# A change to a kernel

A Trainium2 kernel in raw Bass. Each change is traced through the code before it is run; then its result is given, and at the end why.

## The kernel

This version passes the check below. Parts that the changes do not touch are left out, as marked.

~~~python
import concourse.bass as bass
from concourse import mybir
from contextlib import ExitStack
FP32 = mybir.dt.float32
U8 = mybir.dt.uint8
ALU = mybir.AluOpType
ACT = mybir.ActivationFunctionType
AX = mybir.AxisListType
P = 128
EPS = 1e-5
def mamba_pass(nc, x, x_t, c_dram, w_u, w_res, w_conv, b_conv, w_x, w_dt, a_log, d_skip, w_out, ident_d, x1):
    NB, T, DM = x.shape
    DI = w_u.shape[2]
    NS = a_log.shape[2]
    KT = DM // P
    ND = DI // P
    TT = T // P
    TAPS = w_conv.shape[2]
    TP = TAPS - 1
    DTR = 32
    B0, C0 = DTR + 1, DTR + 1 + NS
    NU = NS // 2
    NC = NU // 2
    H = P // 2
# ... lines 25 to 30 stand in the diff
    MERGES = 3
    SUMS = (4, 5, 7)
    FREED_BY_MERGE = {0: 0, 1: 0, 2: 1, 3: 1, 6: 2}
    NEEDS_MERGE = {4: 1, 5: 1, 7: 2}
    NSUM = len(SUMS)
    BANK_A, BANK_B = 6, 7
    ctx = ExitStack()
    with ctx:
        def sb(name, shape, dt=FP32):
            return ctx.enter_context(nc.sbuf_tensor("mamba_" + name, shape, dt))
        def sem(name):
            return ctx.enter_context(nc.semaphore(name))
        wu = [sb(f"wu{i}", [P, KT, P]) for i in range(2)]
        wres = [sb(f"wres{i}", [P, KT, P]) for i in range(2)]
        wout = sb("wout", [P, ND, DM])
        wx = sb("wx", [P, ND, P])
        wdt = sb("wdt", [P, ND, P])
        wcv = sb("wcv", [P, ND, TAPS])
        bcv = sb("bcv", [P, ND])
        a_neg = sb("a_neg", [P, ND, NS])
        dsk = sb("dsk", [P, ND])
        ident = sb("ident", [P, P])
        eye2 = sb("eye2", [P, H])
        small = sb("small", [P, 8])
        eps, tick, rstd = small[:, 0:1], small[:, 1:2], small[:, 4:4 + TT]
        xt = [sb(f"xt{i}", [P, KT, T]) for i in range(2)]
        u = [sb(f"u{i}", [P, ND, T]) for i in range(2)]
        gate = [sb(f"gate{i}", [P, T]) for i in range(2)]
        delta = sb("delta", [P, ND, T])
        diag_b = sb("diag_b", [P, NU, TT, H, 2])
# ... lines 61 to 67 left out
        xres = sb("xres", [P, TT, DM])
        st6 = sb("st6", [P, TT, 6])
        mv = sb("mv", [P, TT, 2])
# ... lines 71 to 80 left out
        taps = sem("taps")
        u_ready = sem("u_ready")
        x_proj = sem("x_proj")
        xdbl_ready = sem("xdbl_ready")
        bt_proj = sem("bt_proj")
        bcol_ready = sem("bcol_ready")
        diag_ready = sem("diag_ready")
        c_stored = sem("c_stored")
        c_loaded = [sem(f"c_loaded{p}") for p in range(NC)]
        dt_proj = sem("dt_proj")
        delta_ready = sem("delta_ready")
        r_proj = sem("r_proj")
        r_taken = sem("r_taken")
        v_ready = sem("v_ready")
        vt_proj = sem("vt_proj")
        vt_ready = sem("vt_ready")
        da_ready = sem("da_ready")
        dbu_ready = sem("dbu_ready")
        scanned = sem("scanned")
        c_done = sem("c_done")
        merged = [sem(f"merged{p}") for p in range(MERGES)]
        summed = sem("summed")
        yt_ready = sem("yt_ready")
        y_back = sem("y_back")
        y_taken = sem("y_taken")
        yg_ready = sem("yg_ready")
        x_loaded = sem("x_loaded")
        o1_proj, o2_proj = sem("o1_proj"), sem("o2_proj")
        z1_done, z2_done = sem("z1_done"), sem("z2_done")
# ... lines 110 to 115 stand in the diff
        rest_loads = [(wx[:], w_x), (wdt[:], w_dt.rearrange("d p q -> p d q")), (dsk[:], d_skip), (wout[:], w_out)]
        def in_blocks(row):
            return row.rearrange("p (i b t) -> p i b t", i=2, b=TT)
        def y_bank(g):
            return 4 + g % 2
        def dt_bank(b, d):
            if d >= EARLY:
                return y_bank(d)
            if b == 0:
                return d
            return (BANK_A, BANK_B, y_bank(5), y_bank(4))[d]
        block = ctx.enter_context(nc.Block())
        @block.sync
        def _(sp):
            def load_wu(n):
                if n >= 2:
                    sp.wait_ge(u_proj, n - 1)
                j = n % ND
                sp.dma_start(wu[n % 2][:], w_u[:, :, j * P:(j + 1) * P]).then_inc(wu_loaded[n % 2], 16)
            def load_wres(g):
                if g >= 2:
                    sp.wait_ge(r_proj, g - 1)
                sp.dma_start(wres[g % 2][:], w_res[g % ND]).then_inc(wres_loaded[g % 2], 16)
            def load_xt(b):
                if b >= 2:
                    sp.wait_ge(r_proj, (b - 1) * ND)
                sp.dma_start(xt[b % 2][:], x_t[b]).then_inc(xt_loaded[b % 2], 16)
            def store_c(b):
                sp.wait_ge(xdbl_ready, b + 1)
# ... lines 145 to 148 left out
            def load_c(b, p):
                if b >= 1:
                    sp.wait_ge(c_done, (b * ND - 1) * NU + 2 * p + 2)
# ... lines 152 to 156 left out
            def store(b, tb):
                sp.wait_ge(normed, b * TT + tb + 1)
                sp.dma_start(x1[b, tb * P:(tb + 1) * P, :], xres[:, tb, :]).then_inc(stored, 16)
            def load_x(b):
                if b >= 1:
                    sp.wait_ge(stored, 16 * TT * b)
                for tb in range(TT):
                    sp.dma_start(xres[:, tb, :], x[b, tb * P:(tb + 1) * P, :]).then_inc(x_loaded, 16)
            for dst, src in first_loads:
                sp.dma_start(dst[:], src).then_inc(w_loaded, 16)
            load_wu(0)
            load_xt(0)
            load_wu(1)
            for dst, src in rest_loads:
                sp.dma_start(dst, src).then_inc(w_rest_loaded, 16)
            for g in range(2):
                load_wres(g)
            load_xt(1)
            for n in range(2, ND):
                load_wu(n)
            store_c(0)
            for p in range(NC):
                load_c(0, p)
            for n in range(ND, ND + 2):
                load_wu(n)
            for b in range(NB):
                feeds = b + 1 < NB
                for d in range(ND):
                    g = b * ND + d
                    n = (b + 1) * ND + 2 * d
                    if d == ND - 1 and feeds:
                        load_c(b + 1, 0)
                    if feeds and d < 4:
# ... lines 190 to 203 stand in the diff
                    if d == ND - 1 and feeds:
                        for p in range(1, NC):
                            load_c(b + 1, p)
            for tb in range(TT):
                store(NB - 1, tb)
            sp.wait_ge(stored, 16 * TT * NB)
        @block.tensor
        def _(pe):
            def u_product(n, bank, kts):
                b, j = n // ND, n % ND
                if kts[0] == 0:
                    pe.wait_ge(xt_loaded[b % 2], 16 * (b // 2 + 1))
                    pe.wait_ge(wu_loaded[n % 2], 16 * (n // 2 + 1))
                    if b == 0:
                        if j >= 4:
                            pe.wait_ge(taps, TP * (n - 3))
                    elif j > 0:
                        pe.wait_ge(taps, TP * n)
                    elif b >= 2:
                        pe.wait_ge(z1_done, (b - 2) * TT + 3)
                for kt in kts:
                    m = nc.tensor.matmul(ps[:, bank, :], wu[n % 2][:, kt, :], xt[b % 2][:, kt, :], start=(kt == 0),
                                         stop=(kt == KT - 1))
                if kts[-1] == KT - 1:
                    m.then_inc(u_proj, 1)
            def x_product(b, js):
                if js[0] == 0:
                    pe.wait_ge(taps, TP * (b * ND + ND))
                for j in js:
                    pe.wait_ge(u_ready, b * ND + j + 1)
                    m = nc.tensor.matmul(ps[:, BANK_A, :], wx[:, j, :], u[b % 2][:, j, :], start=(j == 0),
                                         stop=(j == ND - 1))
                if js[-1] == ND - 1:
                    m.then_inc(x_proj, 1)
            def b_columns(b):
                pe.wait_ge(xdbl_ready, b + 1)
                for tb in range(TT):
                    for i in range(2):
                        t0 = (i * TT + tb) * H
                        m = nc.tensor.matmul(ps[i * H:(i + 1) * H, BANK_A, tb * P:tb * P + NS], xdbl[:, t0:t0 + H],
                                             ident[:, B0:B0 + NS], start=True, stop=True, tile_position=(0, i * H))
                m.then_inc(bt_proj, 1)
            def dt_product(b, d):
                if d >= EARLY:
                    if d == 4:
# ... lines 249 to 256 stand in the diff
                    elif d == 1:
                        pe.wait_ge(r_taken, (b - 1) * ND + 6)
                    elif d == 2:
                        pe.wait_ge(vt_ready, (b - 1) * ND + 7)
                    else:
                        pe.wait_ge(y_taken, (b - 1) * ND + 5)
                nc.tensor.matmul(ps[:, dt_bank(b, d), :], wdt[:, d, :], xdbl[:], start=True,
                                 stop=True).then_inc(dt_proj, 1)
            def res_product(g, kts):
                b, d = g // ND, g % ND
                if kts[0] == 0:
                    pe.wait_ge(wres_loaded[g % 2], 16 * (g // 2 + 1))
                    if d == 0:
                        if b >= 1:
                            pe.wait_ge(z1_done, b * TT)
                    elif d == 6 and b + 1 < NB:
                        pe.wait_ge(delta_ready, (b + 1) * ND + 2)
                    elif d == 7:
                        pe.wait_ge(z1_done, b * TT + 2)
                    else:
                        pe.wait_ge(r_taken, g)
                for kt in kts:
                    m = nc.tensor.matmul(ps[:, BANK_B, :], wres[g % 2][:, kt, :], xt[b % 2][:, kt, :], start=(kt == 0),
                                         stop=(kt == KT - 1))
                if kts[-1] == KT - 1:
                    m.then_inc(r_proj, 1)
            def v_transposes(g):
# ... lines 284 to 293 stand in the diff
                for tb in range(TT):
                    m = nc.tensor.transpose(ps[:, y_bank(g - 1), tb * P:(tb + 1) * P],
                                            v[:, tb].rearrange("p i t -> p (i t)"), ident[:])
                m.then_inc(vt_proj, 1)
            def b_products(q):
                g, k = q // NU, q % NU
                s = q % 2
                if k == 0:
                    pe.wait_ge(vt_ready, g + 1)
                if g % ND == 0:
                    pe.wait_ge(diag_ready, (g // ND) * NU + k + 1)
                if q >= 2:
                    pe.wait_ge(scanned, q - 1)
                for tb in range(TT):
                    for i in range(2):
                        m = nc.tensor.matmul(ps[:, 2 * s + i, tb * P:(tb + 1) * P],
                                             v_t[g % 2][i * H:(i + 1) * H, tb * P:(tb + 1) * P],
                                             diag_b[i * H:(i + 1) * H, k, tb].rearrange("p t n -> p (t n)"),
                                             start=True, stop=True, tile_position=(i * H, 0))
                m.then_inc(dbu_ready, 1)
            def state_sum(g, k):
                b, d = g // ND, g % ND
                if k == SUMS[0]:
                    if g + 1 < NG:
# ... lines 318 to 327 stand in the diff
                r = (g * NU + k) % NR
                for i in range(2):
                    for tb in range(TT):
                        m = nc.tensor.matmul(ps[:, y_bank(g), tb * P:(tb + 1) * P],
                                             ring[:, r, i, tb * P:(tb + 1) * P], ident[:], is_transpose=True,
                                             start=(k == SUMS[0] and i == 0 and tb == 0),
                                             stop=(k == SUMS[-1] and i == 1 and tb == TT - 1), skip_group_check=True)
                m.then_inc(summed, 1)
            def y_transposes(g):
                pe.wait_ge(yt_ready, g + 1)
                for tb in range(TT):
                    m = nc.tensor.transpose(ps[:, y_bank(g), tb * P:(tb + 1) * P], y_t[:, tb * P:(tb + 1) * P],
                                            ident[:])
                m.then_inc(y_back, 1)
            def out_first(b, tb, ds):
                bank = BANK_A if tb % 2 == 0 else BANK_B
                if ds[0] == 0:
                    if tb == 0:
                        if b + 1 < NB:
                            pe.wait_ge(delta_ready, (b + 1) * ND + 1)
                        else:
                            pe.wait_ge(z1_done, (b - 1) * TT + 3)
                    elif tb == 2:
                        pe.wait_ge(z1_done, b * TT + 1)
                    else:
                        pe.wait_ge(r_taken, b * ND + 7 + tb // 2)
                for d in ds:
                    pe.wait_ge(yg_ready, b * ND + d + 1)
                    m = nc.tensor.matmul(ps[:, bank, :], u[b % 2][:, d, tb * P:(tb + 1) * P], wout[:, d, :],
                                         start=(d == 0), stop=(d == MOST[tb] - 1))
                if ds[-1] == MOST[tb] - 1:
                    m.then_inc(o1_proj, 1)
            def out_second(b, tb, bank):
                for d in range(MOST[tb], ND):
                    pe.wait_ge(yg_ready, b * ND + d + 1)
                    m = nc.tensor.matmul(ps[:, bank, :], u[b % 2][:, d, tb * P:(tb + 1) * P], wout[:, d, :],
                                         start=(d == MOST[tb]), stop=(d == ND - 1))
                m.then_inc(o2_proj, 1)
            def step(b, d, k):
                g = b * ND + d
                q = g * NU + k
                feeds, back = b + 1 < NB, b >= 1
                if q + 1 < TOTAL:
# ... lines 371 to 376 left out
                if feeds and d < 4:
                    n = (b + 1) * ND + 2 * d
                    if k < 2:
                        u_product(n, BANK_A, [2 * k, 2 * k + 1])
                    if k in (4, 5):
                        u_product(n + 1, BANK_A, [2 * k - 8, 2 * k - 7])
                if k == 2:
                    res_product(g, [0, 1])
                if k == (6 if d < 5 else 4):
                    res_product(g, [2, 3])
                if feeds and d == 4:
                    if k in (1, 2):
                        x_product(b + 1, [2 * k - 2, 2 * k - 1])
                    if k in (4, 5):
                        x_product(b + 1, [2 * k - 4, 2 * k - 3])
                    if k == 7:
                        b_columns(b + 1)
                if d >= MOST[0] + 1:
                    tb = 2 * (d - MOST[0] - 1)
                    if k < 2:
                        out_first(b, tb, [2 * k, 2 * k + 1] if tb else [[0, 1], [2]][k])
                    if k in (4, 5):
                        out_first(b, tb, [k if tb else k - 1])
                    if k == 6:
                        out_first(b, tb + 1, [0, 1, 2])
                    if k == 7:
                        out_first(b, tb + 1, list(range(3, MOST[tb + 1])))
                if k == 4 and g >= 1:
                    y_transposes(g - 1)
# ... lines 406 to 412 stand in the diff
                        dt_product(b + 1, e)
                if back and (d, k) == (0, 7):
                    pe.wait_ge(vt_ready, g + 2)
                    out_second(b - 1, 0, y_bank(g))
# ... lines 417 to 428 stand in the diff
            pe.wait_ge(w_rest_loaded, 16 * len(rest_loads))
            x_product(0, range(ND))
            pe.wait_ge(xdbl_ready, 1)
            for d in range(EARLY):
                dt_product(0, d)
            b_columns(0)
            v_transposes(0)
            pe.wait_ge(delta_ready, EARLY)
            b_products(0)
            for b in range(NB):
                for d in range(ND):
                    for k in range(NU):
                        step(b, d, k)
            for k in SUMS:
                state_sum(NG - 1, k)
            y_transposes(NG - 1)
            for tb in range(TT):
                out_second(NB - 1, tb, tb)
        @block.scalar
        def _(act):
            def exp_tables():
                nc.scalar.preload_act_table_set("natural_log_exp_and_others")
            def last_tap(n, bank):
                b, j = n // ND, n % ND
                act.wait_ge(u_proj, n + 1)
                if b >= 2:
                    if j == 0:
                        act.wait_ge(o1_proj, (b - 1) * TT)
                    elif j == MOST[0]:
                        act.wait_ge(o2_proj, (b - 1) * TT)
                nc.scalar.activation(u[b % 2][:, j, :], ps[:, bank, :], ACT.Identity, bias=bcv[:, j:j + 1],
                                     scale=wcv[:, j, TP:TAPS]).then_inc(tap_last, 1)
            def silu_u(n):
                b, j = n // ND, n % ND
                act.wait_ge(taps, TP * (n + 1))
                nc.scalar.activation(u[b % 2][:, j, :], u[b % 2][:, j, :], ACT.Silu).then_inc(u_ready, 1)
            def take_xdbl(b):
                act.wait_ge(x_proj, b + 1)
                if b >= 1:
                    act.wait_ge(c_stored, 16 * b)
                nc.scalar.activation(xdbl[:], ps[:, BANK_A, :], ACT.Identity,
                                     bias=ident[:, DTR:DTR + 1]).then_inc(xdbl_ready, 1)
            def softplus(b, d):
                act.wait_ge(dt_proj, b * ND + d + 1)
                nc.scalar.activation(delta[:, d, :], ps[:, dt_bank(b, d), :], ACT.Softplus).then_inc(delta_ready, 1)
            def take_vt(g):
                act.wait_ge(vt_proj, g + 1)
                nc.scalar.copy(v_t[g % 2][:], ps[:, y_bank(g - 1), :]).then_inc(vt_ready, 1)
            def decay(q):
                g, k = q // NU, q % NU
                d = g % ND
                if k == 0:
                    act.wait_ge(delta_ready, g + 1)
                if q >= NR:
                    g0, k0 = (q - NR) // NU, (q - NR) % NU
                    if k0 in SUMS:
                        act.wait_ge(summed, g0 * NSUM + SUMS.index(k0) + 1)
                    else:
                        act.wait_ge(merged[FREED_BY_MERGE[k0]], 16 * (g0 + 1))
                for i in range(2):
                    a = nc.scalar.activation(ring[:, q % NR, i, :], delta[:, d, :], ACT.Exp,
                                             scale=a_neg[:, d, 2 * k + i:2 * k + i + 1])
                a.then_inc(da_ready, 1)
            def take_res(g):
                act.wait_ge(r_proj, g + 1)
                if g >= 2:
                    act.wait_ge(yg_ready, g - 1)
                nc.scalar.activation(gate[g % 2][:], ps[:, BANK_B, :], ACT.Silu).then_inc(r_taken, 1)
            def take_yt(g):
                act.wait_ge(summed, (g + 1) * NSUM)
                if g >= 1:
                    act.wait_ge(y_back, g)
                nc.scalar.copy(y_t[:], ps[:, y_bank(g), :]).then_inc(yt_ready, 1)
            def rstd_of(b, tb):
                i = b * (TT // 2) + tb // 2
                act.wait_ge(stats, 2 * (b * TT + tb + 2))
                nc.scalar.activation(rstd[:, tb:tb + 2], mv[:, tb:tb + 2, 1], ACT.Ln, bias=eps[:]).then_inc(rstd_ln, 1)
                act.wait_ge(rstd_ln, i + 1)
                nc.scalar.activation(rstd[:, tb:tb + 2], rstd[:, tb:tb + 2], ACT.Exp, scale=-0.5
                                     ).then_inc(rstd_ready, 1)
            def step(b, d, k):
                g = b * ND + d
                q = g * NU + k
                feeds, back = b + 1 < NB, b >= 1
                n = (b + 1) * ND + 2 * d
# ... lines 514 to 527 stand in the diff
                    if feeds and d == 4:
                        silu_u(n - 1)
                        exp_tables()
                if k == 5:
                    if g + 1 < NG:
                        take_vt(g + 1)
                    if d >= 5:
                        take_res(g)
                        exp_tables()
                if k == 6 and feeds:
                    if d < 4:
# ... lines 539 to 544 stand in the diff
                        silu_u(n - 1)
                    if feeds and d < 4:
                        silu_u(n)
                    if d == 2:
                        for e in (4, 5):
                            softplus(b, e)
                    exp_tables()
                if k == 7 and d == 5 and feeds:
# ... lines 553 to 560 stand in the diff
            for j in range(ND):
                last_tap(j, j % 4)
                if j >= 1:
                    silu_u(j - 1)
            silu_u(ND - 1)
            take_xdbl(0)
            for d in range(EARLY):
                softplus(0, d)
            take_vt(0)
            exp_tables()
            for q in range(AHEAD):
                decay(q)
            for b in range(NB):
                for d in range(ND):
                    for k in range(NU):
                        step(b, d, k)
# ... lines 577 to 582 stand in the diff
                b, j = n // ND, n % ND
                lag = c + 1
                if c == 0:
                    dve.wait_ge(tap_last, n + 1)
                else:
                    dve.wait_ge(taps, n * TP + c)
                nc.vector.scalar_tensor_tensor(u[b % 2][:, j, lag:], ps[:, bank, 0:T - lag],
                                               wcv[:, j, TP - lag:TAPS - lag], u[b % 2][:, j, lag:],
                                               ALU.mult, ALU.add).then_inc(taps, 1)
            def take_bcol(b):
                dve.wait_ge(bt_proj, b + 1)
                nc.vector.tensor_copy(b_col[:], ps[:, BANK_A, :].rearrange("p (a c) -> p a c", a=TT)[:, :, 0:NS]
                                      ).then_inc(bcol_ready, 1)
            def make_diag(b, k):
                dve.wait_ge(bcol_ready, b + 1)
                nc.vector.tensor_tensor(diag_b[:, k], eye2[:].unsqueeze(1).unsqueeze(3).broadcast_to([P, TT, H, 2]),
                                        b_col[:, :, 2 * k:2 * k + 2].unsqueeze(2).broadcast_to([P, TT, H, 2]),
                                        ALU.mult).then_inc(diag_ready, 1)
            def scan(q):
                s = q % 2
                dve.wait_ge(dbu_ready, q + 1)
                dve.wait_ge(da_ready, q + 1)
                both = ps[:, 2 * s:2 * s + 2, :].rearrange("p a t -> p (a t)")
                r = q % NR
                for i in range(2):
                    m = nc.vector.tensor_tensor_scan(ring[:, r, i, :], ring[:, r, i, :], both[:, bass.ds(i, T, 2)],
                                                     0.0, ALU.mult, ALU.add)
                m.then_inc(scanned, 1)
            def take_y(g):
                b, d = g // ND, g % ND
                dve.wait_ge(y_back, g + 1)
                nc.vector.scalar_tensor_tensor(u[b % 2][:, d, :], u[b % 2][:, d, :], dsk[:, d:d + 1],
                                               ps[:, y_bank(g), :], ALU.mult, ALU.add).then_inc(y_taken, 1)
            def add_first(b, tb):
                if tb == 0:
                    dve.wait_ge(x_loaded, 16 * TT * (b + 1))
                dve.wait_ge(o1_proj, b * TT + tb + 1)
                nc.vector.tensor_tensor(xres[:, tb, :], ps[:, BANK_A if tb % 2 == 0 else BANK_B, :], xres[:, tb, :],
                                        ALU.add).then_inc(z1_done, 1)
            def add_second(b, tb, bank):
                n = b * TT + tb
                dve.wait_ge(o2_proj, n + 1)
                dve.wait_ge(z1_done, n + 1)
                nc.vector.tensor_tensor(xres[:, tb, :], ps[:, bank, :], xres[:, tb, :], ALU.add).then_inc(z2_done, 1)
                dve.wait_ge(z2_done, n + 1)
                nc.vector.bn_stats(st6[:, tb, :], xres[:, tb, :]).then_inc(stats, 1)
# ... lines 629 to 638 stand in the diff
                feeds, back = b + 1 < NB, b >= 1
                n = (b + 1) * ND + 2 * d
                scan(q)
                if k == 5 and g >= 1:
                    take_y(g - 1)
                if feeds and d < 4:
                    if k == 2:
                        conv_tap(n, BANK_A, 0)
                        conv_tap(n, BANK_A, 1)
                    if k == 3:
                        conv_tap(n, BANK_A, 2)
                    if k == 6:
                        conv_tap(n + 1, BANK_A, 0)
                    if k == 7:
                        conv_tap(n + 1, BANK_A, 1)
                        conv_tap(n + 1, BANK_A, 2)
                if feeds and d == 5 and k == 0:
                    take_bcol(b + 1)
                if feeds and d == ND - 1:
                    make_diag(b + 1, k)
                if back and d == 0 and k == 0:
                    add_first(b - 1, 3)
                if back and (d, k) == (1, 0):
# ... lines 662 to 674 stand in the diff
                    add_first(b, 1)
                if d == 7 and k == 6:
                    add_first(b, 2)
            dve.wait_ge(a_exp, 1)
            nc.vector.tensor_scalar(a_neg[:], a_neg[:], -1.0, None, ALU.mult).then_inc(consts, 1)
            nc.vector.memset(eps[:], EPS).then_inc(consts, 1)
            for i in range(2):
                nc.vector.tensor_copy(eye2[i * H:(i + 1) * H, :], ident[i * H:(i + 1) * H, i * H:(i + 1) * H]
                                      ).then_inc(consts, 1)
            dve.wait_ge(consts, 4)
            for j in range(ND):
                for c in range(TP):
                    conv_tap(j, j % 4, c)
            dve.wait_ge(w_rest_loaded, 16 * len(rest_loads))
            take_bcol(0)
            for k in range(NU):
                make_diag(0, k)
            for b in range(NB):
                for d in range(ND):
                    for k in range(NU):
                        step(b, d, k)
            add_first(NB - 1, TT - 1)
# ... lines 697 to 704 stand in the diff
                b, d = g // ND, g % ND
                pool.wait_ge(delta_ready, g + 1)
                pool.wait_ge(u_ready, g + 1)
                if g >= 1:
                    pool.wait_ge(vt_proj, g)
                nc.gpsimd.tensor_tensor(v[:].rearrange("p b i t -> p i b t"), in_blocks(delta[:, d, :]),
                                        in_blocks(u[b % 2][:, d, :]), ALU.mult).then_inc(v_ready, 1)
            def times_c(q):
                g, k = q // NU, q % NU
                if g % ND == 0 and k % 2 == 0:
                    pool.wait_ge(c_loaded[k // 2], 16 * (g // ND + 1))
                pool.wait_ge(scanned, q + 1)
                nc.gpsimd.tensor_tensor(ring[:, q % NR], ring[:, q % NR], c_row[:, 2 * k:2 * k + 2, :],
                                        ALU.mult).then_inc(c_done, 1)
            def merge(g, p):
                r0, r2, r4, r6 = ((g * NU + k) % NR for k in (0, 2, 4, 6))
                if p == 0:
                    pool.wait_ge(c_done, g * NU + 4)
                    dst, src = ring[:, r2:r2 + 2], ring[:, r0:r0 + 2]
                elif p == 1:
                    pool.wait_ge(c_done, g * NU + 6)
                    pool.wait_ge(merged[0], 16 * (g + 1))
                    dst, src = ring[:, r4:r4 + 2], ring[:, r2:r2 + 2]
                else:
                    pool.wait_ge(c_done, g * NU + 8)
                    dst, src = ring[:, r6 + 1], ring[:, r6]
                nc.gpsimd.dma_start(dst, src, accum_op=ALU.add).then_inc(merged[p], 16)
            def gate_y(g):
                b, d = g // ND, g % ND
                pool.wait_ge(y_taken, g + 1)
                pool.wait_ge(r_taken, g + 1)
                nc.gpsimd.tensor_tensor(u[b % 2][:, d, :], gate[g % 2][:], u[b % 2][:, d, :],
                                        ALU.mult).then_inc(yg_ready, 1)
            pool.wait_ge(consts, 4)
            make_v(0)
            for g in range(NG):
                for k in range(NU):
# ... lines 742 to 745 left out
                    times_c(g * NU + k)
# ... lines 747 to 749 left out
def cross_attention_ffn_pass(nc, x1, ctx_t, attn_mask, pad_mask, wq, wk, wv, wo, bq, bk, bv, bo,
                             wr, wkf, wvf, mu_r, mu_k, ident_d, out):
    NB, T, DM = x1.shape
    NK = ctx_t.shape[2] // NB
    KT = DM // P
    TT = T // P
# ... lines 756 to 777 left out
    with ctx:
        def sb(name, shape, dt=FP32):
            return ctx.enter_context(nc.sbuf_tensor("xf_" + name, shape, dt))
        def sem(name):
            return ctx.enter_context(nc.semaphore("xf_" + name))
# ... lines 783 to 809 left out
        st6, mv, rstd = sb("st6", [P, TT, 6]), sb("mv", [P, TT, 2]), sb("rstd", [P, TT])
# ... lines 811 to 1013 left out
        def _(act):
            act.wait_ge(kv_loaded, 16 * len(kv_loads))
            act.wait_ge(zeroed, 2)
            for half in range(NB // KB):
                for j in range(KT):
                    act.wait_ge(a_filled, half * KT + j + 1)
                    for i in range(HB):
                        r0 = i * DK
                        s = nc.scalar.activation(
                            kbd[r0:r0 + DK, half * KB:(half + 1) * KB, j, i * NK:(i + 1) * NK],
                            ps[r0:r0 + DK, j, 0:KB * NK].rearrange("p (b n) -> p b n", b=KB),
                            ACT.Identity, bias=bk_s[r0:r0 + DK, j:j + 1])
# ... lines 1026 to 1033 left out
            def front_q(b):
                a = front_a(b)
                for j in range(KT):
                    act.wait_ge(a_filled, a + (KT + j + 1))
                    nc.scalar.activation(qt[:, j, :], ps[:, j, :], ACT.Identity,
                                         bias=bq_s[:, j:j + 1]).then_inc(a_taken, 1)
            def rstd_of(stats, n, var, dst, ln_done, done, b):
                act.wait_ge(stats, b * n + n)
                nc.scalar.activation(dst[:], var[:, :, 1], ACT.Ln, bias=eps[:]).then_inc(ln_done, 1)
                act.wait_ge(ln_done, b + 1)
                nc.scalar.activation(dst[:], dst[:], ACT.Exp, scale=-0.5).then_inc(done, 1)
# ... lines 1045 to 1048 left out
            def scale_x2(a, dst, mu):
                for kt in range(KT):
                    act.wait_ge(a_taken, a + (kt + 1))
                    nc.scalar.activation(dst[:, kt, :], x2t[:, kt, 1:], ACT.Copy,
                                         scale=mu[:, kt:kt + 1]).then_inc(scaled, 1)
# ... lines 1054 to 1062 left out
            def rstd_ffn(b):
                rstd_of(z3_stats, 2 * TT, gmv, grstd, rstd3_ln, rstd3, b)
# ... lines 1065 to 1082 left out
            def row(b, par):
                first = isinstance(b, int) and b == 0
                front_x(b)
                if not first:
                    rstd_of(z2_stats, 2 * TT, mv, rstd, rstd2_ln, rstd2, b - 1)
# ... lines 1088 to 1108 left out
            rstd_of(z2_stats, 2 * TT, mv, rstd, rstd2_ln, rstd2, NB - 1)
# ... lines 1110 to 1118 left out
        def _(dve):
# ... lines 1120 to 1125 left out
            nc.vector.tensor_scalar(am[:], am_u[:], MASKED, None, ALU.mult).then_inc(consts, 1)
            nc.vector.tensor_scalar(pm[:], pm_u[:], MASKED, None, ALU.mult).then_inc(consts, 1)
            nc.vector.tensor_scalar(omr[:], mur[:], -1.0, 1.0, ALU.mult, ALU.add).then_inc(consts, 1)
            nc.vector.tensor_scalar(omk[:], muk[:], -1.0, 1.0, ALU.mult, ALU.add).then_inc(consts, 1)
# ... lines 1130 to 1132 left out
            def mix(b, which):
                dst, om = ((xk, omk), (xr, omr))[which]
                for kt in range(KT):
                    dve.wait_ge(scaled, b * (2 * KT) + (which * KT + kt + 1))
                    nc.vector.scalar_tensor_tensor(dst[:, kt, :], x2t[:, kt, 0:T], om[:, kt:kt + 1], dst[:, kt, :],
                                                   ALU.mult, ALU.add).then_inc(mixed, 1)
            def shares_of(b, tb):
# ... lines 1140 to 1144 left out
                nc.vector.tensor_tensor(total[:, tb], total[:, tb], live[:, tb], ALU.mult).then_inc(shares, 1)
                dve.wait_ge(shares, n + 3)
                nc.vector.reciprocal(total[:, tb], total[:, tb]).then_inc(shares, 1)
            def softmax(b, first):
# ... lines 1149 to 1152 left out
                for tb in range(TT):
                    for j in range(KT):
                        dve.wait_ge(v_filled, v + (tb * KT + j + 1))
                        nc.vector.scalar_tensor_tensor(
# ... lines 1157 to 1159 left out
                            ALU.mult, ALU.add).then_inc(v_taken, 1)
# ... lines 1161 to 1169 left out
            def norms(b, par, stats_mv, rs, ready, done):
                dve.wait_ge(ready, b + 1)
                for tb in range(TT):
                    nc.vector.tensor_scalar(xn[par][:, tb, :], xn[par][:, tb, :], stats_mv[:, tb, 0:1],
                                            rs[:, tb:tb + 1], ALU.subtract, ALU.mult).then_inc(done, 1)
            def ffn_out(b, a, v, par):
                dve.wait_ge(a_taken, a + FFN)
                for tb in range(TT):
                    dve.wait_ge(v_filled, v + (tb + 1))
                    nc.vector.tensor_tensor(r_s[:, tb, :], r_s[:, tb, :], ps[:, 4 + tb, :], ALU.mult
# ... lines 1180 to 1188 left out
            def attention_out(b, par):
                v = out_v(b)
                for tb in range(TT):
# ... lines 1192 to 1200 left out
                    nc.vector.bn_aggr(mv[:, tb, :], st6[:, tb, :]).then_inc(z2_stats, 1)
            def row(b, par):
                first = isinstance(b, int) and b == 0
                if not first:
                    norms(b - 1, 1 - par, mv, rstd, rstd2, normed2)
# ... lines 1206 to 1212 left out
            norms(NB - 1, last, mv, rstd, rstd2, normed2)
# ... lines 1214 to 1218 left out
        def _(pool):
# ... lines 1220 to 1228 left out
            def softmax(b):
                def centre(tb):
                    pool.wait_ge(topped, b * TT + tb + 1)
                    nc.gpsimd.tensor_tensor(pr[:, tb], pr[:, tb], top[:, tb].unsqueeze(2).broadcast_to([P, NH, NK]),
                                            ALU.subtract).then_inc(centred, 1)
                def weigh(tb):
                    pool.wait_ge(shares, (b * TT + tb) * 4 + 4)
                    nc.gpsimd.tensor_tensor(pr[:, tb], pr[:, tb], total[:, tb].unsqueeze(2).broadcast_to([P, NH, NK]),
                                            ALU.mult).then_inc(probs, 1)
# ... lines 1238 to 1242 left out
            def squares(b, a):
                for j in range(KT):
                    pool.wait_ge(a_taken, a + (KT + j + 1))
                    nc.gpsimd.tensor_tensor(kf[:, j, :], kf[:, j, :], kf[:, j, :], ALU.mult).then_inc(squared, 1)
# ... lines 1247 to 1313 left out
~~~

## The check

Each version is built for the chip and then run in the instruction-level simulator with its race detector on. The run must end, and the outputs must be finite and agree with the reference within bounds. A version can fail by a data race, a semaphore race, a deadlock, NaN or inf, wrong values, a read of memory that it has not written, or a refusal by the build. The simulator fills memory that was never written with NaN and refuses most reads of bytes that still belong to an earlier tile.

## Change 1, to the kernel above

~~~diff
--- before.py
+++ after.py
@@ -25,6 +25,7 @@
     NG = NB * ND
     TOTAL = NG * NU
     AHEAD = 3
+    DECAYS = ((3,), (), (4,), (5,), (6,), (7, 8), (9,), (10,))
     EARLY = 4
     MOST = (5, 5, 6, 6)
     NR = 10
@@ -110,6 +111,7 @@
         stats = sem("stats")
         rstd_ln = sem("rstd_ln")
         rstd_ready = sem("rstd_ready")
+        shifted = sem("shifted")
         normed = sem("normed")
         stored = sem("stored")
         first_loads = [(ident, ident_d), (wcv, w_conv), (bcv, b_conv), (a_neg, a_log)]
@@ -190,14 +192,14 @@
                         for m in (n + 2, n + 3):
                             if m < NG:
                                 load_wu(m)
-                    if b >= 1 and d in (2, 3):
-                        for tb in (2 * d - 4, 2 * d - 3):
+                    if b >= 1 and d in (2, 4):
+                        for tb in (d - 2, d - 1):
                             store(b - 1, tb)
                     if g + 2 < NG:
                         load_wres(g + 2)
                     if d == ND - 1 and b + 2 < NB:
                         load_xt(b + 2)
-                    if d == 4:
+                    if d == 5:
                         load_x(b)
                     if d == 4 and feeds:
                         store_c(b + 1)
@@ -249,8 +251,10 @@
                         pe.wait_ge(vt_ready, b * ND + 4)
                     elif d == 5:
                         pe.wait_ge(y_taken, b * ND + 2)
+                    elif d == 6:
+                        pe.wait_ge(y_taken, b * ND + 3)
                     else:
-                        pe.wait_ge(delta_ready, b * ND + d - 1)
+                        pe.wait_ge(vt_ready, b * ND + 5)
                 elif b >= 1:
                     if d == 0:
                         pe.wait_ge(bcol_ready, b + 1)
@@ -284,10 +288,10 @@
                 b, d = g // ND, g % ND
                 if g >= 3:
                     pe.wait_ge(y_taken, g - 2)
-                if b >= 1 and d in (2, 3):
-                    pe.wait_ge(z2_done, (b - 1) * TT + 2 * d - 2)
-                if d == 4:
-                    pe.wait_ge(delta_ready, b * ND + 8)
+                if b >= 1 and d in (2, 3, 4):
+                    pe.wait_ge(z2_done, (b - 1) * TT + d)
+                if d in (4, 5):
+                    pe.wait_ge(delta_ready, b * ND + d + 2)
                 if d == 7 and b + 1 < NB:
                     pe.wait_ge(delta_ready, (b + 1) * ND + 4)
                 pe.wait_ge(v_ready, g + 1)
@@ -318,10 +322,12 @@
                         pe.wait_ge(vt_ready, g + 2)
                     else:
                         pe.wait_ge(y_taken, g - 1)
-                    if d < 2 and b >= 1:
-                        pe.wait_ge(z2_done, (b - 1) * TT + 2 * d + 1)
+                    if d == 0 and b >= 1:
+                        pe.wait_ge(z2_done, (b - 1) * TT + 1)
                     elif d == 2:
-                        pe.wait_ge(delta_ready, b * ND + 7)
+                        pe.wait_ge(delta_ready, b * ND + 5)
+                    elif d == 3:
+                        pe.wait_ge(delta_ready, b * ND + 8)
                     elif d == 5 and b + 1 < NB:
                         pe.wait_ge(delta_ready, (b + 1) * ND + 3)
                 pe.wait_ge(merged[NEEDS_MERGE[k]], 16 * (g + 1))
@@ -406,7 +412,7 @@
                 if d == 2 and k == 6:
                     for e in (4, 5):
                         dt_product(b, e)
-                if d == 3 and k < 2:
+                if d == 4 and k < 2:
                     dt_product(b, 6 + k)
                 if feeds and d == 5 and k in (5, 6, 7):
                     for e in {5: [0], 6: [1, 2], 7: [3]}[k]:
@@ -417,12 +423,13 @@
                 if back and (d, k) == (1, 0):
                     pe.wait_ge(y_taken, g - 1)
                     out_second(b - 1, 1, y_bank(g))
-                if back and (d, k) == (1, 6):
-                    pe.wait_ge(vt_ready, g + 2)
+                if back and (d, k) == (2, 0):
+                    pe.wait_ge(y_taken, g - 1)
                     out_second(b - 1, 2, y_bank(g))
-                if back and (d, k) == (1, 7):
-                    pe.wait_ge(y_taken, g)
-                    out_second(b - 1, 3, y_bank(g - 1))
+                if back and (d, k) == (3, 0):
+                    pe.wait_ge(y_taken, g - 1)
+                    pe.wait_ge(delta_ready, b * ND + 6)
+                    out_second(b - 1, 3, y_bank(g))
             pe.wait_ge(w_loaded, 16 * len(first_loads))
             for j in range(ND):
                 u_product(j, j % 4, range(KT))
@@ -514,14 +521,12 @@
                 if k == 2:
                     if feeds and d < 4:
                         last_tap(n, BANK_A)
-                    if d == 3:
+                    if d == 4:
                         for e in (6, 7):
                             softplus(b, e)
                         exp_tables()
-                    if back and d == 2:
-                        rstd_of(b - 1, 2)
-                if k == 3 and back and d == 1:
-                    rstd_of(b - 1, 0)
+                if k == 3 and back and d in (1, 3):
+                    rstd_of(b - 1, d - 1)
                 if k == 4:
                     if g >= 1:
                         take_yt(g - 1)
@@ -539,6 +544,9 @@
                         last_tap(n + 1, BANK_A)
                     if d == 4:
                         take_xdbl(b + 1)
+                if k == 6 and back and d in (1, 3):
+                    for tb in (d - 1, d):
+                        norm(b - 1, tb)
                 if k == 7 and d < 5:
                     take_res(g)
                     if feeds and 1 <= d < 4:
@@ -553,8 +561,13 @@
                     for e in range(EARLY):
                         softplus(b + 1, e)
                     exp_tables()
-                if q + AHEAD < TOTAL:
-                    decay(q + AHEAD)
+                for ahead in DECAYS[k]:
+                    if g * NU + ahead < TOTAL:
+                        decay(g * NU + ahead)
+            def norm(b, tb):
+                act.wait_ge(shifted, b * (TT // 2) + tb // 2 + 1)
+                nc.scalar.activation(xres[:, tb, :], xres[:, tb, :], ACT.Identity, bias=mv[:, tb, 0:1],
+                                     scale=rstd[:, tb:tb + 1]).then_inc(normed, 1)
             act.wait_ge(w_loaded, 16 * len(first_loads))
             nc.scalar.activation(a_neg[:], a_neg[:], ACT.Exp).then_inc(a_exp, 1)
             act.wait_ge(consts, 4)
@@ -577,6 +590,8 @@
             take_yt(NG - 1)
             for tb in range(0, TT, 2):
                 rstd_of(NB - 1, tb)
+                for e in (tb, tb + 1):
+                    norm(NB - 1, e)
         @block.vector
         def _(dve):
             def conv_tap(n, bank, c):
@@ -629,10 +644,11 @@
                 dve.wait_ge(stats, 2 * n + 1)
                 nc.vector.tensor_copy(tick[:], eps[:])
                 nc.vector.bn_aggr(mv[:, tb, :], st6[:, tb, :]).then_inc(stats, 1)
-            def norm(b, tb):
-                dve.wait_ge(rstd_ready, b * (TT // 2) + tb // 2 + 1)
-                nc.vector.tensor_scalar(xres[:, tb, :], xres[:, tb, :], mv[:, tb, 0:1], rstd[:, tb:tb + 1],
-                                        ALU.subtract, ALU.mult).then_inc(normed, 1)
+            def shift_of(b, tb):
+                i = b * (TT // 2) + tb // 2
+                dve.wait_ge(rstd_ready, i + 1)
+                nc.vector.scalar_tensor_tensor(mv[:, tb:tb + 2, 0], mv[:, tb:tb + 2, 0], -1.0, rstd[:, tb:tb + 2],
+                                               ALU.mult, ALU.mult).then_inc(shifted, 1)
             def step(b, d, k):
                 g = b * ND + d
                 q = g * NU + k
@@ -662,13 +678,12 @@
                     add_second(b - 1, 0, y_bank(g - 1))
                 if back and (d, k) == (1, 1):
                     add_second(b - 1, 1, y_bank(g))
-                if back and (d, k) == (1, 7):
+                if back and (d, k) == (2, 1):
                     add_second(b - 1, 2, y_bank(g))
-                if back and (d, k) == (2, 0):
+                if back and (d, k) == (3, 1):
                     add_second(b - 1, 3, y_bank(g))
-                if back and (d, k) in ((1, 5), (2, 4)):
-                    for tb in (2 * d - 2, 2 * d - 1):
-                        norm(b - 1, tb)
+                if back and (d, k) in ((1, 5), (3, 5)):
+                    shift_of(b - 1, d - 1)
                 if d == 6 and k == 6:
                     add_first(b, 0)
                 if d == 7 and k == 0:
@@ -697,8 +712,8 @@
             take_y(NG - 1)
             for tb in range(TT):
                 add_second(NB - 1, tb, tb)
-            for tb in range(TT):
-                norm(NB - 1, tb)
+            for tb in range(0, TT, 2):
+                shift_of(NB - 1, tb)
         @block.gpsimd
         def _(pool):
             def make_v(g):
~~~

### Trace

1. The diff, in order.
- `DECAYS` is added: eight tuples that set which decays the scalar engine issues at each k.
- The semaphore `shifted` is added.
- On the sync queue, `store` pairs move to d in (2, 4) with tb = d-2, d-1, and `load_x(b)` moves to d == 5 (xres).
- `dt_product`: d == 6 waits `y_taken`, and d == 7 waits `vt_ready` (banks 4 and 5).
- `v_transposes` waits `z2_done` for d 2, 3, 4 and `delta_ready` for d 4, 5.
- `state_sum` has new waits for d 0, 2, 3, and its d == 1 wait is dropped.
- dt products 6 and 7 move to d == 4; `out_second` tb 2 moves to (2,0) and tb 3 to (3,0).
- On scalar, softplus 6 and 7 move to (4,2), `rstd_of` to (1,3) and (3,3), `norm` is added at (1,6) and (3,6), and the decays follow the table.
- On vector, `shift_of` replaces `norm`, `add_second` tb 2 moves to (2,1) and tb 3 to (3,1); the tails follow.

2. Shapes. The k tests and `MERGES` give NU = 8, `MOST` and the d tests give ND = 8, and TT = 4. TP and NB are not printed as numbers. The code has branches for b >= 2 in `load_xt`, `u_product` and `last_tap`.

3. Decays. Does the table skip or advance one? For g the offsets issued are 3 at k=0, none at k=1, 4 at k=2, 5 at k=3, 6 at k=4, 7 and 8 at k=5, 9 at k=6, 10 at k=7. With `AHEAD` = 3 the first trip starts with 0 to 2 done, the table covers 3 to 10 once, and the next g starts at 11 = 8 + 3. The last g is cut by `g * NU + ahead < TOTAL`. The old code issued offset k+3 at k, so none is earlier. Offset 7 (slot of k0 = 5 in g-1) waits `summed`, which `take_yt(g-1)` at k=4 already needs. The count closes.

4. Shift and norm. `shift_of` writes mv[:, tb:tb+2, 0] = mean × -1 × rstd after `rstd_ready`, and `norm` computes rstd·x + shift, the old result. `rstd_of` reads column 1, already finished. For b-1, tb=0: `rstd_of` at scalar (1,3), `shift_of` at vector (1,5), `norm` at (1,6) waiting `shifted` 2(b-1)+1. tb=2: (3,3), (3,5), (3,6), with `shifted` 2(b-1)+2. xres is two-dimensional per tb and the bias and scale are [P,1]. This is legal.

5. xres reuse. `store(b-1, 0)` and 1 are at d=2, 2 and 3 at d=4, each waiting `normed`. `load_x(b)` at d=5 waits `stored` 16·TT·b, which is all four. `add_first(b, 0)` at (6,6) waits `x_loaded`. Order holds.

6. Bank 4 for a middle b: `take_y` of d=0, then `out_second` tb 2 at (2,0) behind `y_taken` b·8+1, `add_second` at (2,1), `v_transposes` of d=3 behind `z2_done` (b-1)·4+3, `take_vt`, dt 4 behind `vt_ready` b·8+4, softplus 4, `state_sum` of d=2 behind `delta_ready` b·8+5. dt 6 waits `y_taken` b·8+3, and `v_transposes` of d=5 waits `delta_ready` b·8+7. Every neighbour pair is closed.

7. Bank 5: the dropped d=1 wait in `state_sum` is covered, because `vt_ready` g+2 follows `v_transposes` of d=2, which waited `z2_done` (b-1)·4+2. dt 5 waits `y_taken` b·8+2; then comes softplus 5; then `out_second` tb 3 at (3,0) behind `pe.wait_ge(delta_ready, b * ND + 6)`; then `v_transposes` of d=4 behind `z2_done` (b-1)·4+4. dt 7 waits `vt_ready` b·8+5, and `state_sum` of d=3 waits `delta_ready` b·8+8. No unordered access. The k at which `state_sum` is issued stands in lines left out.

8. Moving `out_second` later delays `o2_proj`. Who waits for that count? `last_tap` does, unchanged: for b >= 2, `elif j == MOST[0]: act.wait_ge(o2_proj, (b - 1) * TT)`. `MOST[0]` is 5. That tap is issued one batch early: at step (b, d) with n = (b+1)·8 + 2d, `last_tap(n + 1, BANK_A)` at k == 6 has j = 2d+1, so j = 5 at d = 2.

9. With b = 1: n+1 = 21, so the tap's own batch is 2 and the wait is `o2_proj` >= 4, all four `out_second(0, tb)`. Before the change the last was at tensor step (1,7), earlier than (2,6). Now tb 0 is at (0,7), tb 1 at (1,0), tb 2 at (2,0), and tb 3 at (3,0). At scalar (2,6) the count can be only 3 until the tensor engine passes (3,0).

10. Can the tensor engine reach that `out_second` without scalar passing (2,6)? At (3,0) it runs in `step`'s order. `u_product(n, BANK_A, [0, 1])` with n = 22, j = 6 comes earlier in the same step. It does `pe.wait_ge(taps, TP * n)`, which needs all taps of product 21. The first of them, `conv_tap(21, BANK_A, 0)`, does `dve.wait_ge(tap_last, n + 1)` = 22, an increment only `last_tap(21)` makes. So tensor waits vector, vector waits scalar, and scalar waits for `o2_proj` 4 from an instruction behind the tensor wait.

11. A second edge closes the same loop: the new wait before tb 3, `delta_ready` 1·8+6 = 14, needs `softplus(1, 5)`, issued by scalar at (2,7), after the blocked (2,6). The Trainium skill states that the scalar queue is strict FIFO, so nothing passes the blocked tap. Tensor matmuls likewise start in program order.

12. Condition: `feeds` at b = 1, so NB >= 3. With NB = 2 the tap's batch is 1 and the wait is skipped. NB is not printed, but branches such as `load_xt(b + 2)` under `b + 2 < NB` and the two `xt` buffers reused at b >= 2 point to more than two batches.

13. Weighing: the arithmetic, xres order and bank handovers hold. The cycle at batch 1, d = 2 to 3, does not depend on timing: scalar at `last_tap(21)`, tensor at `u_product(22)`, vector at `conv_tap(21)`. The forecast is a run that stops with the engines waiting on each other.

Verdict before the run: it deadlocks (chance of passing: 4 in 100).

### Result

The version deadlocked.

~~~text
DeadlockException: Deadlock detected!
simulate(): machine quiescent with 42 timeline(s) still parked — deadlock:
  core 0 I-10075: parked on SemWait { wait: SyncWait { sync_type: semaphore, id: 145, ant_name: Some("o2_proj"), wait_mode: sem_ge_imm, wait_value: Some(4), wait_reg: None }, receive_overhead_ns: 8 }
  core 0 I-12899: parked on SemWait { wait: SyncWait { sync_type: semaphore, id: 111, ant_name: Some("tap_last"), wait_mode: sem_ge_imm, wait_value: Some(22), wait_reg: None }, receive_overhead_ns: 7 }
  core 0 I-15735: parked on SemWait { wait: SyncWait { sync_type: semaphore, id: 133, ant_name: Some("scanned"), wait_mode: sem_ge_imm, wait_value: Some(88), wait_reg: None }, receive_overhead_ns: 35 }
  core 0 I-165: parked on SemWait { wait: SyncWait { sync_type: semaphore, id: 110, ant_name: Some("u_proj"), wait_mode: sem_ge_imm, wait_value: Some(23), wait_reg: None }, receive_overhead_ns: 0 }
  core 0 I-2141: parked on SemWait { wait: SyncWait { sync_type: semaphore, id: 133, ant_name: Some("scanned"), wait_mode: sem_ge_imm, wait_value: Some(88), wait_reg: None }, receive_overhead_ns: 29 }
[cut]
~~~

## Trying a fix

Step 9 found it: `o2_proj` 4 is scalar's, `tap_last` 22 vector's; tensor likely holds one `scanned` 88, before step 10's `u_product`. The message is cut. `MOST` lets slice 5 wait for tb 0 and 1 only; slice 6 needs all four, keeping the moved `out_second` calls.

~~~diff
--- before.py
+++ after.py
@@ -463,4 +463,6 @@
                         act.wait_ge(o1_proj, (b - 1) * TT)
                     elif j == MOST[0]:
+                        act.wait_ge(o2_proj, (b - 2) * TT + 2)
+                    elif j == MOST[2]:
                         act.wait_ge(o2_proj, (b - 1) * TT)
                 nc.scalar.activation(u[b % 2][:, j, :], ps[:, bank, :], ACT.Identity, bias=bcv[:, j:j + 1],
~~~

At scalar (2,6) the tap needs only counts from tensor (0,7) and (1,0). The full count moves to scalar (3,2), behind tensor (3,0), whose waits need scalar only through (2,7). Later increments follow the counted ones on the tensor queue, so no semaphore race is expected. Slice 5 is read by `out_second` for tb 0 and 1 alone. The remaining risk is a hidden fault at (3,1) to (4,1) of batch 1. Chance of passing: 87 in 100.

The patched version passed the check.

By `MOST`, slice 5 needs only the first two `out_second` calls. The pass agrees with that, and the named risk at (3,1) to (4,1) did not appear; it was not run on a chip. `out_first` also reads slice 5, for tb 2 and 3, and the unchanged `o1_proj` wait at j = 0, earlier on the scalar queue, covers those reads. Placing the tensor queue at `scanned` 88 rests on left-out lines, and the pass does not test it. The patch cures the fault, keeps the whole change, and no other printed wait needs mending.

## Why change 1 failed

The rule is that a wait may ask only for work that can finish without any instruction queued behind that wait. It comes from the order of the queues in the code; the Trainium skill adds that the scalar queue is strict FIFO. In the passing kernel the fourth `out_second` of a batch stood at (1,7), ahead of the tap at (2,6), and that placement protected the wait. A chip would hang too (not run).

The trace in hindsight. Steps 8 to 10 decided it: the unchanged `o2_proj` wait at j = 5 falls at scalar (2,6), before tensor (3,0).

Step 13 is likely false in "tensor at `u_product(22)`". Two waits for `scanned` 88 are printed, and by the code `times_c(87)` and `b_products(89)` ask for that count, so the tensor queue likely parked on the latter. Its call is in left-out lines, likely ahead of `u_product`. The cycle has the same cause.

Step 12 guessed NB from branches. The printed `tap_last` 22, which is product 21 of batch 2, settles that NB is at least 3. Step 7 left the issue point of `state_sum` open, and neither the failure nor the pass of the patched version settles it. Step 1 is wrong to call the d 0 wait of `state_sum` new: its count, `(b - 1) * TT + 1`, is the same before and after.

To carry over. When a change moves a producer later, find every wait on its semaphore, including unchanged ones in work issued a batch ahead, and ask whether the producer, at its new place, needs anything queued behind that wait. Check too which slice the waiting write overwrites and which calls read that slice.
